# Shared expert packed over both token halves in one chunk of the expert loop, with its loads, routing rows, matmuls and chunk order

A Trainium2 kernel in raw Bass, reviewed for correctness before it was run.

## The reference

~~~python
import numpy as np
import jax
import jax.numpy as jnp
def _softmax(x, axis=-1):
    return jax.nn.softmax(x, axis=axis)
def _gelu(x):
    return jax.nn.gelu(x, approximate=True)
def _silu(x):
    return jax.nn.silu(x)
def _sigmoid(x):
    return jax.nn.sigmoid(x)
def _layernorm(x, axis=-1, eps=1e-05):
    m = jnp.mean(x, axis=axis, keepdims=True)
    v = jnp.var(x, axis=axis, keepdims=True)
    return (x - m) / jnp.sqrt(v + eps)
def _scatter_add(tgt, idx, src, axis=0):
    return tgt.at[idx].add(src)
def _segment_sum(src, seg, n):
    return jax.ops.segment_sum(src, seg, n)
kernel_name = 'mk_flamingo_gated_d2_seqx_r8_a93770'
def setup_inputs(seed: int=0):
    np.random.seed(seed)
    _w = jnp.asarray
    def _rec_inputs():
        import jax
        import jax.numpy as jnp
        _rk = jax.random.key(seed)
        x = 0.0001212 + 1 * jax.random.normal(jax.random.fold_in(_rk, 1), (4, 256, 256), jnp.float32)
        _lenS = 256 - jax.random.randint(jax.random.fold_in(_rk, 7), (4,), 0, max(1, 256 // 4) + 1, jnp.int32)
        _lenS2 = 256 - jax.random.randint(jax.random.fold_in(_rk, 8), (4,), 0, max(1, 256 // 4) + 1, jnp.int32)
        _ctx_2048P = jax.random.normal(jax.random.fold_in(_rk, 11), (4, 16, 256), jnp.float32)
        _ctx_2048c = jax.random.dirichlet(jax.random.fold_in(_rk, 511), 0.3 * jnp.ones((16,), jnp.float32), (4, 256))
        _ctx_2048t = jnp.einsum('bsk,bkd->bsd', _ctx_2048c, _ctx_2048P)
        _ctx_2048t = _ctx_2048t * jax.lax.rsqrt(jnp.mean(jnp.square(_ctx_2048t)) + 1e-12) * 0.953939
        ctx_2048 = 0.000173663 + 1.0001 * (_ctx_2048t + 0.3 * jax.random.normal(jax.random.fold_in(_rk, 611), (4, 256, 256), jnp.float32))
        _g = jax.random.normal(jax.random.fold_in(_rk, 9001), (2, 2), jnp.float32)
        _g = jnp.sign(_g) * jnp.maximum(jnp.abs(_g), 1.0) + (_g == 0) * 1.0
        g_xattn = _g[0]
        g_ffn = _g[1]
        return (x, ctx_2048, g_xattn, g_ffn)
    x, ctx_2048, g_xattn, g_ffn = _rec_inputs()
    def _L0_xattn_setup():
        import jax, jax.numpy as jnp
        import numpy as np
        B_DIM, T_DIM, C_DIM = (16, 128, 256)
        def _wkv(w, u, k, v):
            Bn, Tn, Cn = k.shape
            NEG_INF = jnp.float32(-1e+38)
            def step(carry, kv_t):
                p, q, o = carry
                kt, vt = kv_t
                no = jnp.maximum(o, u + kt)
                A = jnp.exp(o - no)
                E = jnp.exp(u + kt - no)
                y = (A * p + E * vt) / (A * q + E)
                no2 = jnp.maximum(w + o, kt)
                A2 = jnp.exp(w + o - no2)
                E2 = jnp.exp(kt - no2)
                return ((A2 * p + E2 * vt, A2 * q + E2, no2), y)
            init = (jnp.zeros((Bn, Cn), k.dtype), jnp.zeros((Bn, Cn), k.dtype), jnp.full((Bn, Cn), NEG_INF, k.dtype))
            kT = jnp.moveaxis(k, 1, 0)
            vT = jnp.moveaxis(v, 1, 0)
            _, yT = jax.lax.scan(step, init, (kT, vT))
            return jnp.moveaxis(yT, 0, 1)
        key = jax.random.key(seed)
        k1, k2, k3, k4 = jax.random.split(key, 4)
        w = -jnp.exp(jax.random.normal(k1, (C_DIM,), jnp.float32))
        u = jax.random.normal(k2, (C_DIM,), jnp.float32)
        k = jax.random.normal(k3, (B_DIM, T_DIM, C_DIM), jnp.float32)
        v = jax.random.normal(k4, (B_DIM, T_DIM, C_DIM), jnp.float32)
        return {'B': B_DIM, 'T': T_DIM, 'C': C_DIM, 'w': w, 'u': u, 'k': k, 'v': v}
    _L0_xattn_all = _L0_xattn_setup()
    _L0_xattn_in = {k: v for k, v in _L0_xattn_all.items() if k in ('w', 'u')}
    del _L0_xattn_all
    def _L0_ffn_setup():
        import jax, jax.numpy as jnp
        import numpy as np
        EPS = 1e-05
        def _quant_weight(w):
            scale = jnp.mean(jnp.abs(w)) + EPS
            wq = jnp.clip(jnp.round(w / scale), -1.0, 1.0)
            return (wq, scale)
        def _quant_act(x):
            s = jnp.max(jnp.abs(x), axis=-1, keepdims=True) / 127.0 + EPS
            xq = jnp.clip(jnp.round(x / s), -128.0, 127.0)
            return (xq, s)
        def _qlinear(x, w):
            wq, ws = _quant_weight(w)
            xq, xs = _quant_act(x)
            y = jnp.einsum('bsi,oi->bso', xq, wq)
            return y * xs * ws
        key = jax.random.key(seed)
        k1, k2, k3, k4 = jax.random.split(key, 4)
        H, I = (256, 1024)
        x = jax.random.normal(k1, (4, 512, H), dtype=jnp.float32)
        w_gate = jax.random.normal(k2, (I, H), dtype=jnp.float32) * (1.0 / np.sqrt(H))
        w_up = jax.random.normal(k3, (I, H), dtype=jnp.float32) * (1.0 / np.sqrt(H))
        w_down = jax.random.normal(k4, (H, I), dtype=jnp.float32) * (1.0 / np.sqrt(I))
        return {'x': x, 'w_gate': w_gate, 'w_up': w_up, 'w_down': w_down}
    _L0_ffn_all = _L0_ffn_setup()
    _L0_ffn_in = {k: v for k, v in _L0_ffn_all.items() if k in ('w_gate', 'w_up', 'w_down')}
    del _L0_ffn_all
    def _L1_xattn_setup():
        import jax, jax.numpy as jnp
        import numpy as np
        DIM = 256
        NHEADS = 32
        HEAD_DIM = DIM // NHEADS
        EPS = 1e-06
        def _rmsnorm(t):
            return t * jax.lax.rsqrt(jnp.mean(t * t, axis=-1, keepdims=True) + EPS)
        key = jax.random.key(seed)
        kx, kc, kq, kk, kv = jax.random.split(key, 5)
        x = jax.random.normal(kx, (2, 512, DIM), dtype=jnp.float32)
        context = jax.random.normal(kc, (2, 64, DIM), dtype=jnp.float32)
        std = 0.02
        Wq = jax.random.normal(kq, (DIM, DIM), dtype=jnp.float32) * std
        Wk = jax.random.normal(kk, (DIM, DIM), dtype=jnp.float32) * std
        Wv = jax.random.normal(kv, (DIM, DIM), dtype=jnp.float32) * std
        return {'x': x, 'context': context, 'Wq': Wq, 'Wk': Wk, 'Wv': Wv}
    _L1_xattn_all = _L1_xattn_setup()
    _L1_xattn_in = {k: v for k, v in _L1_xattn_all.items() if k in ('Wq', 'Wk', 'Wv')}
    del _L1_xattn_all
    def _L1_ffn_setup():
        import jax, jax.numpy as jnp
        import numpy as np
        H = 256
        E = 64
        I = 64
        SI = 64
        TOP_K = 8
        B, T = (2, 64)
        key = jax.random.key(seed)
        ks = jax.random.split(key, 8)
        s = 0.02
        return {'h': jax.random.normal(ks[0], (B, T, H), jnp.float32), 'gate_w': jax.random.normal(ks[1], (E, H), jnp.float32) * s, 'gu_w': jax.random.normal(ks[2], (E, 2 * I, H), jnp.float32) * s, 'dp_w': jax.random.normal(ks[3], (E, H, I), jnp.float32) * s, 'sh_gate_w': jax.random.normal(ks[4], (SI, H), jnp.float32) * s, 'sh_up_w': jax.random.normal(ks[5], (SI, H), jnp.float32) * s, 'sh_down_w': jax.random.normal(ks[6], (H, SI), jnp.float32) * s, 'sh_gate1_w': jax.random.normal(ks[7], (1, H), jnp.float32) * s}
    _L1_ffn_all = _L1_ffn_setup()
    _L1_ffn_in = {k: v for k, v in _L1_ffn_all.items() if k in ('gate_w', 'gu_w', 'dp_w', 'sh_gate_w', 'sh_up_w', 'sh_down_w', 'sh_gate1_w')}
    del _L1_ffn_all
    return {'x': x, 'ctx_2048': ctx_2048, 'g_xattn': g_xattn, 'g_ffn': g_ffn, 'L0_xattn_w': _L0_xattn_in['w'], 'L0_xattn_u': _L0_xattn_in['u'], 'L0_ffn_w_gate': _L0_ffn_in['w_gate'], 'L0_ffn_w_up': _L0_ffn_in['w_up'], 'L0_ffn_w_down': _L0_ffn_in['w_down'], 'L1_xattn_Wq': _L1_xattn_in['Wq'], 'L1_xattn_Wk': _L1_xattn_in['Wk'], 'L1_xattn_Wv': _L1_xattn_in['Wv'], 'L1_ffn_gate_w': _L1_ffn_in['gate_w'], 'L1_ffn_gu_w': _L1_ffn_in['gu_w'], 'L1_ffn_dp_w': _L1_ffn_in['dp_w'], 'L1_ffn_sh_gate_w': _L1_ffn_in['sh_gate_w'], 'L1_ffn_sh_up_w': _L1_ffn_in['sh_up_w'], 'L1_ffn_sh_down_w': _L1_ffn_in['sh_down_w'], 'L1_ffn_sh_gate1_w': _L1_ffn_in['sh_gate1_w']}
def reference(x, ctx_2048, g_xattn, g_ffn, L0_xattn_w, L0_xattn_u, L0_ffn_w_gate, L0_ffn_w_up, L0_ffn_w_down, L1_xattn_Wq, L1_xattn_Wk, L1_xattn_Wv, L1_ffn_gate_w, L1_ffn_gu_w, L1_ffn_dp_w, L1_ffn_sh_gate_w, L1_ffn_sh_up_w, L1_ffn_sh_down_w, L1_ffn_sh_gate1_w):
    import jax
    import jax.numpy as jnp
    def _L0_xattn_ref(B, T, C, w, u, k, v):
        import jax, jax.numpy as jnp
        import numpy as np
        B_DIM, T_DIM, C_DIM = (16, 128, 256)
        def _wkv(w, u, k, v):
            Bn, Tn, Cn = k.shape
            NEG_INF = jnp.float32(-1e+38)
            def step(carry, kv_t):
                p, q, o = carry
                kt, vt = kv_t
                no = jnp.maximum(o, u + kt)
                A = jnp.exp(o - no)
                E = jnp.exp(u + kt - no)
                y = (A * p + E * vt) / (A * q + E)
                no2 = jnp.maximum(w + o, kt)
                A2 = jnp.exp(w + o - no2)
                E2 = jnp.exp(kt - no2)
                return ((A2 * p + E2 * vt, A2 * q + E2, no2), y)
            init = (jnp.zeros((Bn, Cn), k.dtype), jnp.zeros((Bn, Cn), k.dtype), jnp.full((Bn, Cn), NEG_INF, k.dtype))
            kT = jnp.moveaxis(k, 1, 0)
            vT = jnp.moveaxis(v, 1, 0)
            _, yT = jax.lax.scan(step, init, (kT, vT))
            return jnp.moveaxis(yT, 0, 1)
        return _wkv(w, u, k, v)
    def _L0_ffn_ref(x, w_gate, w_up, w_down):
        import jax, jax.numpy as jnp
        import numpy as np
        EPS = 1e-05
        def _quant_weight(w):
            scale = jnp.mean(jnp.abs(w)) + EPS
            wq = jnp.clip(jnp.round(w / scale), -1.0, 1.0)
            return (wq, scale)
        def _quant_act(x):
            s = jnp.max(jnp.abs(x), axis=-1, keepdims=True) / 127.0 + EPS
            xq = jnp.clip(jnp.round(x / s), -128.0, 127.0)
            return (xq, s)
        def _qlinear(x, w):
            wq, ws = _quant_weight(w)
            xq, xs = _quant_act(x)
            y = jnp.einsum('bsi,oi->bso', xq, wq)
            return y * xs * ws
        gate = jax.nn.silu(_qlinear(x, w_gate))
        up = _qlinear(x, w_up)
        return _qlinear(gate * up, w_down)
    def _L1_xattn_ref(x, context, Wq, Wk, Wv):
        import jax, jax.numpy as jnp
        import numpy as np
        DIM = 256
        NHEADS = 32
        HEAD_DIM = DIM // NHEADS
        EPS = 1e-06
        def _rmsnorm(t):
            return t * jax.lax.rsqrt(jnp.mean(t * t, axis=-1, keepdims=True) + EPS)
        b, n, _ = x.shape
        m = context.shape[1]
        q = x @ Wq.T
        k_raw = context @ Wk.T
        v_raw = context @ Wv.T
        q = q.reshape(b, n, NHEADS, HEAD_DIM).transpose(0, 2, 1, 3)
        kv = jnp.concatenate([k_raw, v_raw], axis=-1)
        kv = kv.reshape(b, m, NHEADS, HEAD_DIM, 2)
        k = kv[..., 0].transpose(0, 2, 1, 3)
        v = kv[..., 1].transpose(0, 2, 1, 3)
        q = _rmsnorm(q)
        k = _rmsnorm(k)
        scale = HEAD_DIM ** (-0.5)
        scores = jnp.einsum('bhnd,bhmd->bhnm', q, k) * scale
        attn = jax.nn.softmax(scores, axis=-1)
        out = jnp.einsum('bhnm,bhmd->bhnd', attn, v)
        return out.transpose(0, 2, 1, 3).reshape(b, n, NHEADS * HEAD_DIM)
    def _L1_ffn_ref(h, gate_w, gu_w, dp_w, sh_gate_w, sh_up_w, sh_down_w, sh_gate1_w):
        import jax, jax.numpy as jnp
        import numpy as np
        H = 256
        E = 64
        I = 64
        SI = 64
        TOP_K = 8
        B, T = (2, 64)
        Bb, Tt, Hh = h.shape
        x = h.reshape(Bb * Tt, Hh)
        N = x.shape[0]
        logits = x @ gate_w.T
        topv, topi = jax.lax.top_k(logits, TOP_K)
        rw = jax.nn.softmax(topv.astype(jnp.float32), axis=-1).astype(x.dtype)
        W = jnp.zeros((N, E), x.dtype).at[jnp.arange(N)[:, None], topi].set(rw)
        gu = jnp.einsum('nh,eih->nei', x, gu_w)
        gate, up = (gu[..., :I], gu[..., I:])
        inter = jax.nn.silu(gate) * up
        inter_w = inter * W[:, :, None]
        out = jnp.einsum('nei,ehi->nh', inter_w, dp_w)
        sh_inter = jax.nn.silu(x @ sh_gate_w.T) * (x @ sh_up_w.T)
        sh_out = sh_inter @ sh_down_w.T
        sh_g = jax.nn.sigmoid(x @ sh_gate1_w.T)
        out = out + sh_g * sh_out
        return out.reshape(Bb, Tt, Hh)
    x = x + jnp.tanh(g_xattn[0]) * _L0_xattn_ref(4, 256, 256, L0_xattn_w, L0_xattn_u, _layernorm(x, axis=-1), ctx_2048)
    x = x + jnp.tanh(g_ffn[0]) * _L0_ffn_ref(_layernorm(x, axis=-1), L0_ffn_w_gate, L0_ffn_w_up, L0_ffn_w_down)
    x = x + jnp.tanh(g_xattn[1]) * _L1_xattn_ref(_layernorm(x, axis=-1), ctx_2048, L1_xattn_Wq, L1_xattn_Wk, L1_xattn_Wv)
    x = x + jnp.tanh(g_ffn[1]) * _L1_ffn_ref(_layernorm(x, axis=-1), L1_ffn_gate_w, L1_ffn_gu_w, L1_ffn_dp_w, L1_ffn_sh_gate_w, L1_ffn_sh_up_w, L1_ffn_sh_down_w, L1_ffn_sh_gate1_w)
    return x
_drawn_inputs = setup_inputs
def setup_inputs(seed=0):
    import zlib
    import numpy as np
    out = dict(_drawn_inputs(seed))
    spreads = {'g_ffn': (-1.0, 0.6)}
    factors = {'L1_ffn_gate_w': 8.0,
     'L1_ffn_gu_w': 8.0,
     'L1_ffn_dp_w': 8.0,
     'L1_ffn_sh_gate_w': 8.0,
     'L1_ffn_sh_up_w': 8.0,
     'L1_ffn_sh_down_w': 8.0,
     'L1_ffn_sh_gate1_w': 8.0}
    for name, (base, spread) in spreads.items():
        noise = np.random.default_rng([zlib.crc32(name.encode()), seed]).standard_normal(out[name].shape)
        drawn = base * np.exp(spread * noise) if base else spread * noise
        out[name] = jnp.asarray(drawn.astype(out[name].dtype))
    for name, factor in factors.items():
        out[name] = (out[name] * factor).astype(out[name].dtype)
    return out
~~~

## The kernel before

This version passed the check below.

Parts that the change does not touch are left out, as marked.

~~~python
from contextlib import ExitStack
import numpy as np
import concourse.bass as bass
from concourse import mybir
F32 = mybir.dt.float32
F16 = mybir.dt.float16
BF16 = mybir.dt.bfloat16
ALU = mybir.AluOpType
ACT = mybir.ActivationFunctionType
AX = mybir.AxisListType
P = 128
B, S, D = 4, 256, 256
NT = B * S
TT = NT // P
HT = TT // 2
HALF = NT // 2
DK = D // P
INNER = 1024
KI = INNER // P
HEADS, HD = 32, 8
GROUPS = HEADS // 4
E, EI = 64, 64
PAIRS = E // 2 + 1
TOPK = 8
LN_EPS = 1e-5
Q_EPS = 1e-5
RMS_EPS = 1e-6
MAGIC = 12582912.0
NEG = -1e38
EXP_LN = "natural_log_exp_and_others"
ACT_SCALE = 16.0
W_SCALE = 64.0
UNSCALE = 1.0 / (ACT_SCALE * W_SCALE)
ROUTING_SCALE = 2.0 ** -6
DOWN_UNSCALE = 1.0 / (ACT_SCALE * W_SCALE * ROUTING_SCALE * W_SCALE)
def bass_flamingo(nc, x_in, ctxT_in, wkv_in, g_in, ffn_in, proj_in, gate_in, gu_in, dp_in,
                  identf_in, identh_in, routing, out):
    with ExitStack() as stack:
        def sb(name, shape, dt=F32):
            return stack.enter_context(nc.sbuf_tensor(name, shape, dt))
        def sem(name):
            return stack.enter_context(nc.semaphore(name))
# ... lines 43 to 58 left out
        rstd = sb("rstd", [P, P])
        hH = sb("hH", [P, DK, NT], F16)
        hL = sb("hL", [P, DK, NT], F16)
        KT = sb("KT", [P, GROUPS, NT], F16)
        vaug = sb("vaug", [P, TT, HEADS, HD + 1])
# ... lines 64 to 78 left out
        def cut(region, start, words):
            return region[:, start:start + words]
        kT = cut(regA, 0, DK * NT).rearrange("p (h t) -> p h t", h=DK)
        fst = [cut(regA, 2048, 2048), cut(regA, 4096, 2048), cut(regB, 6144, 2048)]
        CH = 2 * S
# ... lines 84 to 88 left out
        QT = cut(regA, 0, 4096).bitcast(F16).rearrange("p (g t) -> p g t", g=GROUPS)
        NE = 4
        Ex = cut(regA, 6144, NE * 1024).rearrange("p (b j n) -> p b j n", b=NE, j=2)
        NO = 3
        oT = cut(regA, 10240, NO * 2048).rearrange("p (b g n) -> p b g n", b=NO, g=GROUPS)
        sgm = cut(regA, 6144, 1024).rearrange("p (b n) -> p b n", b=2)
        inter = cut(regA, 7168, 1024).rearrange("p (b n) -> p b n", b=2)
        inH = cut(regA, 8192, 512).bitcast(F16).rearrange("p (b n) -> p b n", b=2)
        inL = cut(regA, 8704, 512).bitcast(F16).rearrange("p (b n) -> p b n", b=2)
        NR = 4
        route = cut(regA, 14336, NR * HALF).rearrange("p (b n) -> p b n", b=NR)
        accS = cut(regA, 12288, 2048).rearrange("p (h t) -> p h t", h=DK)
        LG = cut(regB, 0, 320).rearrange("p (t e) -> p t e", t=HT)
# ... lines 102 to 105 left out
        NW = 8
        NS = 2
        PW = 2 * DK * P + D
        mwH = cut(regB, 2048, NW * PW // 2).bitcast(F16).rearrange("p (b n) -> p b n", b=NW)
        mwL = cut(regB, 2048 + NW * PW // 2, NW * PW // 2).bitcast(F16).rearrange("p (b n) -> p b n", b=NW)
        WT = cut(regA, 4096, HALF)
        mst = cut(regA, 4096 + HALF, NS * PW).rearrange("p (b n) -> p b n", b=NS)
        YN = cut(regB, 0, 2048).rearrange("p (h t) -> p h t", h=DK)
        fw = cut(regB, 2048, 3072).bitcast(BF16)
# ... lines 115 to 140 left out
        ps = stack.enter_context(nc.psum_tensor("ps", [P, 8 * 512], F32))
        def bank(i, n=1):
            return ps[:, 512 * i:512 * (i + n)]
        ld_x = [sem(f"ld_x{i}") for i in range(2)]
        ld_const = sem("ld_const")
        ld_ctx = sem("ld_ctx")
        ld_proj = sem("ld_proj")
        ld_ffn = [sem(f"ld_ffn{i}") for i in range(3)]
        ld_pair = [sem(f"ld_pair{i}") for i in range(NS)]
        WT_stored = sem("WT_stored")
        ld_route = [sem(f"ld_route{i}") for i in range(NR)]
# ... lines 152 to 199 left out
        hH_ready = sem("hH_ready")
        hL_ready = sem("hL_ready")
        score_done = sem("score_done")
        prob_ready = sem("prob_ready")
        pv_done = sem("pv_done")
        oT_ready = sem("oT_ready")
        o_turned = sem("o_turned")
        x3_done = sem("x3_done")
        logit_done = sem("logit_done")
        LG_ready = sem("LG_ready")
        ex_ready = sem("ex_ready")
        W_ready = sem("W_ready")
        W_turned = sem("W_turned")
        WT_ready = sem("WT_ready")
        mwH_ready = sem("mwH_ready")
        mwL_ready = sem("mwL_ready")
        egu_done = sem("egu_done")
        esilu_done = sem("esilu_done")
        et_done = sem("et_done")
        inter_ready = sem("inter_ready")
        inH_ready = sem("inH_ready")
        inL_ready = sem("inL_ready")
        edown_done = sem("edown_done")
        acc_read = sem("acc_read")
        acc_read_v = sem("acc_read_v")
        acc_turned = sem("acc_turned")
        out_ready = sem("out_ready")
        out_done = sem("out_done")
        x_rows = x_in.rearrange("(t p) d -> p t d", p=P)
        out_rows = out.rearrange("(t p) d -> p t d", p=P)
        CHUNKS = [(p, 0) for p in range(NW)] + [(p, 1) for p in range(NW)]
        CHUNKS += [(p, h) for p in range(NW, PAIRS - NW) for h in range(2)]
        CHUNKS += [(p, 0) for p in range(PAIRS - NW, PAIRS)] + [(p, 1) for p in range(PAIRS - NW, PAIRS)]
        NCH = len(CHUNKS)
        LAST_USE = [max(c for c in range(NCH) if CHUNKS[c][0] == p) for p in range(PAIRS)]
        FETCH_AT = {}
        for c in range(2, NCH + 1):
            p = NW + len(FETCH_AT)
            if p < PAIRS and LAST_USE[p - NW] <= c - 2:
                FETCH_AT[p] = c
        FETCHED = {c: p for p, c in FETCH_AT.items()}
        FIRST_DONE = max(c for c in range(NCH) if CHUNKS[c][1] == 0)
        NORM_TILES = [(0, 4), (4, 8), (0, 4), (4, 8), (0, 4), (4, 6), (6, 8), (0, 4), (4, 8)]
        FORMER = {2: 0, 3: 1, 4: 2, 5: 3, 6: 3, 7: 4, 8: 6}
        FFN_NORMS = (2, 3)
        SPLIT_NORMS = (4, 5, 6, 7, 8)
        def normed_rows(q):
            return sum(b - a for i, (a, b) in enumerate(NORM_TILES[:q]) if i not in FFN_NORMS)
        def halves_before(q):
            return DK * SPLIT_NORMS.index(q)
        VECTOR_ROWS = (8, 9)
        ROW_RUNS = [(0, 4), (4, 8), (8, 10), (10, 12), (12, 14), (14, 16)]
        BESIDE = {
            0: [("project", 10), ("stats", 5)], 1: [("project", 11), ("norm", 5)], 2: [("rows", 3), ("turn", 5)],
            3: [("split", 10), ("split", 11), ("project", 12)], 4: [("turn_rows", 10), ("project", 13)],
            5: [("turn_rows", 11), ("rows", 4)], 6: [("stats", 6), ("split", 12), ("split", 13)],
            7: [("norm", 6), ("turn_rows", 12)], 8: [("turn_rows", 13)], 9: [("turn", 6)], 10: [("project", 14)],
            11: [("project", 15)], 12: [("rows", 5)], 13: [("split", 14), ("split", 15)], 14: [("turn_rows", 14)],
            15: [("turn_rows", 15)], 16: [("heads_out", 0)], 17: [("heads_out", 1)],
            18: [("heads_out", 2)], 19: [("heads_out", 3)], 20: [("stats", 7)], 21: [("norm", 7)],
            22: [("turn", 7)], 23: [("logits", 0)], 24: [("weigh", 0)], 25: [("turn_weights", 0)],
            26: [("weights", 0)], 27: [("weights", 1), ("weights", 2)], 28: [("weights", 3), ("heads_out", 4)],
            29: [("weights", 4), ("heads_out", 5)], 30: [("weights", 5), ("weights", 6)], 31: [("weights", 7)],
        }
        BESIDE_EXPERTS = {
            0: [("heads_out", 6)], 1: [("heads_out", 7), ("stats", 8)], 2: [("norm", 8)], 3: [("turn", 8)],
            4: [("logits", 1)], 5: [("weigh", 1)], 6: [("turn_weights", 1)],
        }
        GATE_BANK = (6, 4)
        OUT_BANK = (0, 1, 4, 5)
        NG = B * GROUPS
        block = stack.enter_context(nc.Block())
        @block.sync
        def _(sp):
            for i in range(2):
                sp.dma_start(x[:, HT * i:HT * (i + 1), :], x_rows[:, HT * i:HT * (i + 1), :]).then_inc(ld_x[i], 16)
                if i == 0:
                    sp.dma_start(identf[:, :], identf_in).then_inc(ld_const, 16)
                    sp.dma_start(wkv[:, :, :], wkv_in).then_inc(ld_const, 16)
                    sp.dma_start(gates[:, :], g_in).then_inc(ld_const, 16)
                    sp.dma_start(identh[:, :], identh_in).then_inc(ld_const, 16)
            for i in range(3):
                sp.dma_start(fst[i], ffn_in[:, i, :]).then_inc(ld_ffn[i], 16)
                if i == 0:
                    sp.dma_start(ctxT[:, :, :], ctxT_in).then_inc(ld_ctx, 16)
            sp.dma_start(proj[:, :, :], proj_in).then_inc(ld_proj, 16)
            sp.dma_start(gate[:, :, :], gate_in).then_inc(ld_proj, 16)
            def load_pair(p):
                if p >= NS:
                    sp.wait_ge(mwH_ready, p - NS + 1)
                    sp.wait_ge(mwL_ready, p - NS + 1)
                sp.dma_start(mst[:, p % NS, 0:2 * DK * P], gu_in[:, p, :]).then_inc(ld_pair[p % NS], 16)
                sp.dma_start(mst[:, p % NS, 2 * DK * P:PW], dp_in[:, p, :]).then_inc(ld_pair[p % NS], 16)
            def store_routing(h):
                sp.wait_ge(WT_ready, h + 1)
                sp.dma_start(routing[:, h * HALF:(h + 1) * HALF], WT[0:E + 1, :]).then_inc(WT_stored, 16)
                sp.wait_ge(WT_stored, 16 * (h + 1))
            sp.wait_ge(x2_done, TT)
            for p in range(NS):
                load_pair(p)
            store_routing(0)
            for p in range(NS, NW + NS):
                load_pair(p)
            for c in range(NCH):
                p, h = CHUNKS[c]
                for q in range(NW + NS, PAIRS):
                    if c == FETCH_AT[q - NS] + 3:
                        load_pair(q)
                if c == NW:
                    store_routing(1)
                if c >= NR:
                    sp.wait_ge(inter_ready, c - NR + 1)
                for i in range(2):
                    row = min(2 * p + i, E)
                    sp.dma_start(route[i * EI:(i + 1) * EI, c % NR, :],
                                 routing[row:row + 1, h * HALF:(h + 1) * HALF].broadcast_to([EI, HALF])
                                 ).then_inc(ld_route[c % NR], 16)
            for h in range(2):
                sp.wait_ge(out_ready, HT * (h + 1))
                sp.dma_start(out_rows[:, HT * h:HT * (h + 1), :], x[:, HT * h:HT * (h + 1), :]).then_inc(out_done, 16)
            sp.wait_ge(out_done, 32)
        @block.gpsimd
        def _(pool):
            def clamp(m):
                pool.wait_ge(fz_ready, m + 1)
                nc.gpsimd.tensor_scalar(fst[m], fst[m], MAGIC + 1.0, MAGIC - 1.0,
                                        ALU.min, ALU.max).then_inc(fclamped, 1)
            def differences(c):
                h, s = c // 2, c % 2
                O = st["O"][:, s]
                k = kT[:, s, h * CH:(h + 1) * CH].rearrange("p (b n) -> p b n", b=2)
                view = {n: wk[n][:, s, :].rearrange("p (b n) -> p b n", b=2) for n in names}
                pool.wait_ge(scan_done, c + 1)
                nc.gpsimd.tensor_tensor(view["A2"], O[:, :, 0:S], O[:, :, 1:S + 1], ALU.subtract).then_inc(diff_done, 1)
                nc.gpsimd.tensor_tensor(view["E2"], k, O[:, :, 1:S + 1], ALU.subtract).then_inc(diff_done, 1)
                nc.gpsimd.tensor_tensor(view["A"], O[:, :, 0:S], view["NO"], ALU.subtract).then_inc(diff_done, 1)
                nc.gpsimd.tensor_tensor(view["E"], k, view["NO"], ALU.subtract).then_inc(diff_done, 1)
            def split(n):
                keys = n < TT
                pool.wait_ge(repH, n + 1)
                R = rep[:, n % 2]
                rows = kc[:, n % HT, :].rearrange("p (h d) -> p h d", h=HEADS).unsqueeze(2).broadcast_to([P, HEADS, 2, HD])
                hi, lo = (R[:, :, 0:4:2, :], R[:, :, 1:4:2, :]) if keys else (R[:, :, 0:2, :], R[:, :, 2:4, :])
                nc.gpsimd.tensor_tensor(lo, rows, hi, ALU.subtract).then_inc(repL, 1)
            for c in range(4):
                differences(c)
# ... lines 346 to 353 left out
        def _(act):
# ... lines 355 to 411 left out
            def split(n):
# ... lines 413 to 415 left out
                keys = n < TT
                dst = rep[:, n % 2, :, 0:4:2, :] if keys else rep[:, n % 2, :, 0:2, :]
                src = kc[:, n % HT, :].rearrange("p (h d) -> p h d", h=HEADS).unsqueeze(2).broadcast_to([P, HEADS, 2, HD])
                nc.scalar.copy(dst, src).then_inc(repH, 1)
            def high_halves(q, b0):
                a, b = NORM_TILES[q]
                act.wait_ge(xn_turned, q + 1)
                for k in range(DK):
                    nc.scalar.copy(hH[:, k, a * P:b * P], bank(b0 + k)[:, 0:(b - a) * P]).then_inc(hH_ready, 1)
            def tokens_to_integers(h):
                for j in range(HT):
# ... lines 427 to 430 left out
            def turned_integers(h, b0):
                act.wait_ge(xn_turned, FFN_NORMS[h] + 1)
                for k in range(DK):
                    nc.scalar.activation(xq[:, k, h * HALF:(h + 1) * HALF], bank(b0 + k), ACT.Identity,
                                         bias=magic[:, 1:2]).then_inc(xq_ready, 1)
            def ffn_silu(t):
# ... lines 437 to 458 left out
            def keys_before_steps(h):
                act.wait_ge(xn_turned, h + 1)
                for k in range(DK):
                    nc.scalar.copy(kT[:, k, h * HALF:(h + 1) * HALF], bank(2 * h + k)).then_inc(kT_ready, 1)
            keys_before_steps(0)
            abs_sum(0)
# ... lines 465 to 514 left out
                if t == 0:
                    nc.scalar.preload_act_table_set(EXP_LN)
                    first_root(HT * HEADS)
                    first_root(HT)
                    nc.scalar.preload_act_table(ACT.Silu)
                elif t == 4:
                    nc.scalar.preload_act_table_set(EXP_LN)
                    first_root(HT)
                    nc.scalar.preload_act_table(ACT.Silu)
                if t + 2 < TT:
                    ffn_silu(t + 2)
                if t == 1:
                    split(4)
                    split(5)
                elif t in (2, 3):
                    split(t + 4)
                elif t == 5:
                    high_halves(4, 0)
                elif t == 6:
                    project(8, bank(0))
                    project(9, bank(1))
            split(8)
            split(9)
            def probabilities(u):
                act.wait_ge(score_done, u + 1)
                if u >= NE:
                    act.wait_ge(pv_done, (u - NE) // 2 + 1)
                nc.scalar.activation(Ex[:, u % NE, :, :], bank(2 * (u % 2), 2).rearrange("p (j n) -> p j n", j=2),
                                     ACT.Exp, scale=float(HD) ** -0.5).then_inc(prob_ready, 1)
            def weights_high(p):
                act.wait_ge(ld_pair[p % NS], 32 * (p // NS + 1))
                if p >= NW:
                    act.wait_ge(edown_done, LAST_USE[p - NW] + 1)
                nc.scalar.activation(mwH[:, p % NW, :], mst[:, p % NS, :], ACT.Copy, scale=W_SCALE).then_inc(mwH_ready, 1)
            def beside(name, i, b0):
                if name == "project":
                    project(i, bank(6))
                elif name == "rows":
                    first_root((ROW_RUNS[i][1] - ROW_RUNS[i][0]) * HEADS)
                elif name == "split":
                    split(i)
                elif name == "norm":
                    first_root(NORM_TILES[i][1] - NORM_TILES[i][0])
                elif name == "weights":
                    weights_high(i)
                elif name == "turn":
                    high_halves(i, b0)
                elif name == "weigh":
                    act.wait_ge(LG_ready, i + 1)
                    for j in range(HT):
                        post(nc.scalar.activation(ex[:, j, :], LG[:, j, 0:E], ACT.Exp, bias=nmx[:, j:j + 1]))
                    nc.scalar.activation(ez[:, :], LG[:, :, E], ACT.Exp, scale=-1.0).then_inc(ex_ready, 1)
                elif name == "turn_weights":
                    act.wait_ge(W_turned, i + 1)
                    if i >= 1:
                        act.wait_ge(WT_stored, 16 * i)
                    nc.scalar.activation(WT[0:E + 1, :], bank(b0)[0:E + 1, :], ACT.Copy,
                                         scale=ROUTING_SCALE).then_inc(WT_ready, 1)
            for n in range(NG):
                probabilities(2 * n)
                probabilities(2 * n + 1)
                for name, i in BESIDE.get(n, ()):
                    beside(name, i, 6)
            def experts_high(d):
                if d >= 2:
                    act.wait_ge(edown_done, d - 1)
                act.wait_ge(inter_ready, d + 1)
                nc.scalar.copy(inH[:, d % 2, :], inter[:, d % 2, :]).then_inc(inH_ready, 1)
            nc.scalar.preload_act_table(ACT.Silu)
            for c in range(NCH + 1):
                if c < NCH:
                    act.wait_ge(egu_done, c + 1)
                    if c >= 2:
                        act.wait_ge(inter_ready, c - 1)
                    nc.scalar.activation(sgm[:, c % 2, :], bank(GATE_BANK[c % 2]), ACT.Silu, scale=UNSCALE).then_inc(esilu_done, 1)
                if c >= 1:
                    experts_high(c - 1)
# ... lines 592 to 599 left out
                if c == FIRST_DONE + 2:
                    act.wait_ge(edown_done, FIRST_DONE + 1)
                    for k in range(DK):
                        nc.scalar.copy(accS[:, k, 0:HALF], bank(k)).then_inc(acc_read, 1)
            act.wait_ge(edown_done, NCH)
            nc.scalar.copy(accS[:, 0, HALF:NT], bank(2)).then_inc(acc_read, 1)
        @block.vector
        def _(dve):
# ... lines 608 to 616 left out
            V = nc.vector
# ... lines 618 to 641 left out
            def norm(q, gain):
# ... lines 643 to 646 left out
                for t in range(a, b):
                    ins = V.tensor_scalar(xn[:, t, :], x[:, t, :], mv[:, t, 0:1], rstd[:, t - a:t - a + 1],
                                          ALU.subtract, ALU.mult)
                    if q in FFN_NORMS:
                        post(ins)
                    else:
                        ins.then_inc(xn_ready, 1)
            def chunk(c):
                h, s = c // 2, c % 2
                two = lambda a: a.rearrange("p (b n) -> p b n", b=2)
                return (h, s, two(kT[:, s, h * CH:(h + 1) * CH]), two(ctxT[:, s, h * CH:(h + 1) * CH]),
                        {n: two(wk[n][:, s, :]) for n in names}, {n: st[n][:, s] for n in st})
            def running_max(c):
                h, s, k, v, W, Z = chunk(c)
                dve.wait_ge(kT_ready, 2 * h + s + 1)
                if c >= 2:
                    dve.wait_ge(exp_done, 4 * (c - 1))
                wb = wkv[:, 0, s:s + 1].broadcast_to([P, S])
                for b in range(2):
                    post(V.tensor_tensor_scan(Z["O"][:, b, 1:S + 1], wb, k[:, b, :], NEG, ALU.add, ALU.max))
# ... lines 667 to 709 left out
            def rows_end(r):
# ... lines 711 to 713 left out
                for n in range(a, b):
                    rows = kc[:, n % HT, :].rearrange("p (h d) -> p h d", h=HEADS)
                    root = rstd[:, (n - a) * HEADS:(n - a + 1) * HEADS]
                    V.tensor_tensor(rows, rows, root.unsqueeze(2).broadcast_to([P, HEADS, HD]),
                                    ALU.mult).then_inc(kn_ready, 1)
                dve.wait_ge(kn_ready, b)
            def split(n):
                dve.wait_ge(repH, n + 1)
                rows = kc[:, n % HT, :].rearrange("p (h d) -> p h d", h=HEADS).unsqueeze(2).broadcast_to([P, HEADS, 2, HD])
                V.tensor_tensor(rep[:, n % 2, :, 2:4, :], rows, rep[:, n % 2, :, 0:2, :], ALU.subtract).then_inc(repL, 1)
            def turn_rows(n, src):
                dve.wait_ge(rep_turned, n + 1)
                dst = KT if n < TT else QT
                t = n % TT
                V.tensor_copy(dst[:, :, t * P:(t + 1) * P],
                              src.bitcast(F16).rearrange("p (g t) -> p g t", g=GROUPS)).then_inc(qk_ready, 1)
            def low_halves(q, b0):
                a, b = NORM_TILES[q]
                for k in range(DK):
                    dve.wait_ge(hH_ready, halves_before(q) + k + 1)
                    V.tensor_tensor(hL[:, k, a * P:b * P], bank(b0 + k)[:, 0:(b - a) * P], hH[:, k, a * P:b * P],
                                    ALU.subtract).then_inc(hL_ready, 1)
            def add_y(h):
# ... lines 737 to 930 left out
            for c in range(NCH + 1):
                d = c - 1
                if c < NCH:
                    dve.wait_ge(esilu_done, c + 1)
                    V.tensor_tensor(sgm[:, c % 2, :], bank(GATE_BANK[c % 2] + 1), sgm[:, c % 2, :], ALU.mult).then_inc(et_done, 1)
                if c >= 1:
                    dve.wait_ge(inH_ready, d + 1)
                    if d >= 2:
                        dve.wait_ge(edown_done, d - 1)
                    V.tensor_tensor(inL[:, d % 2, :], inter[:, d % 2, :], inH[:, d % 2, :], ALU.subtract).then_inc(inL_ready, 1)
                if c < NCH:
                    dve.wait_ge(et_done, c + 1)
# ... lines 943 to 948 left out
                if c == FIRST_DONE + 3:
                    experts_residual(0)
            dve.wait_ge(edown_done, NCH)
            V.tensor_copy(accS[:, 1, HALF:NT], bank(3)).then_inc(acc_read_v, 1)
            experts_residual(1)
        @block.tensor
        def _(pe):
            T = nc.tensor
            def turn_norm(q, b0):
                a, b = NORM_TILES[q]
                for t in range(a, b):
# ... lines 960 to 963 left out
                    for k in range(DK):
                        mm = T.transpose(bank(b0 + k)[:, (t - a) * P:(t - a + 1) * P], xn[:, t, k * P:(k + 1) * P], identf[:, :])
                mm.then_inc(xn_turned, 1)
            def three_pass(out_ap, wH, wL, aH, aL):
                n = 0
# ... lines 969 to 973 left out
            def project(n, dst):
                keys = n < TT
                t = n % TT
                H, L = (ctxH, ctxL) if keys else (hH, hL)
                if keys:
                    pe.wait_ge(splitL, 3)
                else:
                    q = 4 if t < HT else 5 + (t - HT) // 2
                    pe.wait_ge(hL_ready, halves_before(q) + DK)
                cols = slice(D, 3 * D) if keys else slice(0, D)
                width = 2 * D if keys else D
                three_pass(dst[:, 0:width],
                           lambda k: H[:, k, t * P:(t + 1) * P], lambda k: L[:, k, t * P:(t + 1) * P],
                           lambda k: projH[:, k, cols], lambda k: projL[:, k, cols]).then_inc(proj_done, 1)
            def turn_rows(n, dst):
                pe.wait_ge(repL, n + 1)
                for g in range(GROUPS):
                    mm = T.transpose(dst.bitcast(F16)[:, g * P:(g + 1) * P],
                                     rep[:, n % 2, 4 * g:4 * g + 4, :, :], identh[:, :])
                mm.then_inc(rep_turned, 1)
            def turn_y(h):
                pe.wait_ge(y_ready, 2 * (h + 1))
                for j in range(HT):
                    for k in range(DK):
                        t = h * HT + j
                        mm = T.transpose(bank(j // 2)[:, (j % 2) * D + k * P:(j % 2) * D + (k + 1) * P],
                                         YN[:, k, t * P:(t + 1) * P], identf[:, :])
                    mm.then_inc(y_turned, 1)
            def widen(t, w, b0):
                for n in range(2):
                    for k in range(DK):
                        mm = T.matmul(bank(b0 + n), xq[:, k, t * P:(t + 1) * P],
                                      w[:, k, n * 512:(n + 1) * 512], start=(k == 0), stop=(k == DK - 1))
                return mm
            def gate_product(t):
                if t >= 1:
# ... lines 1010 to 1015 left out
            def turn_hidden(t):
                pe.wait_ge(hz_ready, t + 1)
                for k in range(KI):
                    mm = T.transpose(bank(6 + k // 4)[:, (k % 4) * P:(k % 4 + 1) * P], fz[:, k * P:(k + 1) * P], identf[:, :])
                mm.then_inc(hz_turned, 1)
            def narrow(t):
                pe.wait_ge(hq_ready, t + 1)
                for k in range(KI):
                    mm = T.matmul(bank(6)[:, 0:D], hq[:, t % 2, k, :], fwd[:, k, :], start=(k == 0), stop=(k == KI - 1))
                mm.then_inc(down_done, 1)
            pe.wait_ge(ld_const, 64)
            turn_norm(0, 0)
            turn_norm(1, 2)
            pe.wait_ge(const_set, 1)
            pe.wait_ge(abs_done, 3)
            T.matmul(bank(7)[:, 0:3], ones[:, :], asum[:, 0:3], start=True, stop=True).then_inc(abs_summed, 1)
            pe.wait_ge(kT_ready, 4)
            turn_y(0)
# ... lines 1034 to 1094 left out
            def beside(name, i, b0):
# ... lines 1096 to 1105 left out
                elif name == "heads_out":
# ... lines 1107 to 1109 left out
                    for g in range(GROUPS):
                        mm = T.transpose(bank(b0 + g // 4)[:, (g % 4) * P:(g % 4 + 1) * P],
                                         oT[:, (i // 2) % NO, g, (i % 2) * P:(i % 2 + 1) * P], identf[:, :])
                    mm.then_inc(o_turned, 1)
                elif name == "logits":
                    take(b0, (LG_ready, i + 1))
                    pe.wait_ge(hL_ready, halves_before(7 + i) + DK)
                    for j in range(HT):
                        t = i * HT + j
                        n = 0
                        for k in range(DK):
                            for a in (hH, hL):
                                for w in (gateH, gateL):
                                    mm = T.matmul(bank(b0)[:, j * P:j * P + E + 1], a[:, k, t * P:(t + 1) * P], w[:, k, :],
                                                  start=(n == 0), stop=(n == 4 * DK - 1))
                                    n += 1
                    mm.then_inc(logit_done, 1)
                elif name == "turn_weights":
                    take(b0, (WT_ready, i + 1))
                    pe.wait_ge(W_ready, i + 1)
                    for j in range(HT):
                        mm = T.transpose(bank(b0)[0:E + 1, j * P:(j + 1) * P], Wf[:, j, :], identf[:, :])
                    mm.then_inc(W_turned, 1)
            def scores(u):
                b, g, jp = u // 16, (u // 2) % GROUPS, u % 2
                if u >= 2:
                    pe.wait_ge(prob_ready, u - 1)
                for mt in range(2):
                    for jj in range(2):
                        r = 32 * (2 * jp + jj)
                        mm = T.matmul(bank(2 * (u % 2) + jj)[:, mt * S:(mt + 1) * S],
                                      KT[r:r + 32, g, b * S + mt * P:b * S + (mt + 1) * P],
                                      QT[r:r + 32, g, b * S:(b + 1) * S], start=True, stop=True)
                mm.then_inc(score_done, 1)
            def weighted_values(n):
                b, g = n // GROUPS, n % GROUPS
                pe.wait_ge(prob_ready, 2 * n + 2)
                if n >= 2:
                    pe.wait_ge(oT_ready, n - 1)
                for mt in range(2):
                    for j in range(4):
                        u = 2 * n + j // 2
                        mm = T.matmul(bank(4 + n % 2)[32 * j:32 * j + HD + 1, 0:S], vaug[:, 2 * b + mt, 4 * g + j, :],
                                      Ex[:, u % NE, j % 2, mt * S:(mt + 1) * S], start=(mt == 0), stop=(mt == 1),
                                      skip_group_check=True)
                mm.then_inc(pv_done, 1)
            for n in range(NG + 1):
                if n % GROUPS == 0 and n < NG:
                    pe.wait_ge(qk_ready, TT + 2 * (n // GROUPS + 1))
                if n < NG:
                    scores(2 * n)
                    scores(2 * n + 1)
                if n >= 1:
                    weighted_values(n - 1)
                for name, i in BESIDE.get(n, ()):
                    beside(name, i, 6)
            def experts_in(c):
                p, h = CHUNKS[c]
                s = p % NW
                pe.wait_ge(mwH_ready, p + 1)
                pe.wait_ge(mwL_ready, p + 1)
                if h == 1:
                    pe.wait_ge(hL_ready, halves_before(8) + DK)
                if c >= 2:
                    pe.wait_ge(et_done, c - 1)
                elif c == 1:
                    pe.wait_ge(oT_ready, NG)
                else:
                    pe.wait_ge(x3_done, 6)
                for i in range(2):
                    at = lambda k: slice((i * DK + k) * P, (i * DK + k + 1) * P)
                    mm = three_pass(bank(GATE_BANK[c % 2] + i), lambda k: mwH[:, s, at(k)], lambda k: mwL[:, s, at(k)],
                                    lambda k: hH[:, k, h * HALF:(h + 1) * HALF],
                                    lambda k: hL[:, k, h * HALF:(h + 1) * HALF])
                mm.then_inc(egu_done, 1)
            def experts_out(c):
                p, h = CHUNKS[c]
                s = p % NW
                pe.wait_ge(inL_ready, c + 1)
                for k in range(DK):
                    at = slice(2 * DK * P + k * P, 2 * DK * P + (k + 1) * P)
                    for n, (w, a) in enumerate(((mwH, inH), (mwH, inL), (mwL, inH))):
                        mm = T.matmul(bank(2 * h + k), w[:, s, at], a[:, c % 2, :], start=(p == 0 and n == 0),
                                      stop=(p == PAIRS - 1 and n == 2), skip_group_check=True)
                mm.then_inc(edown_done, 1)
            def turn_sums(h):
                pe.wait_ge(acc_read, DK + h)
                for t in range(HT * h, HT * (h + 1)):
                    for k in range(DK):
                        mm = T.transpose(bank(OUT_BANK[t // 2])[:, (t % 2) * D + k * P:(t % 2) * D + (k + 1) * P],
                                         accS[:, k, t * P:(t + 1) * P], identf[:, :])
                    mm.then_inc(acc_turned, 1)
            for c in range(NCH + 2):
                if c < NCH:
                    experts_in(c)
                if c >= 2:
                    experts_out(c - 2)
                for name, i in BESIDE_EXPERTS.get(c, ()):
                    beside(name, i, 2)
                if c == FIRST_DONE + 3:
                    turn_sums(0)
            pe.wait_ge(acc_read_v, 1)
            turn_sums(1)
def kernel(x, ctx_2048, g_xattn, g_ffn, L0_xattn_w, L0_xattn_u, L0_ffn_w_gate, L0_ffn_w_up, L0_ffn_w_down,
           L1_xattn_Wq, L1_xattn_Wk, L1_xattn_Wv, L1_ffn_gate_w, L1_ffn_gu_w, L1_ffn_dp_w,
           L1_ffn_sh_gate_w, L1_ffn_sh_up_w, L1_ffn_sh_down_w, L1_ffn_sh_gate1_w):
    import concourse.bacc as _bacc
    from concourse.bass_utils import run_bass_kernel_spmd as _run
    A = np.asarray
    def rows(a):
        a = A(a)
        return a.reshape(-1, P, a.shape[-1]).transpose(1, 0, 2)
    x = A(x)
    g_x, g_f = A(g_xattn), A(g_ffn)
    gains = np.broadcast_to(np.stack([g_x[0], g_f[0], g_x[1], g_f[1]]), (P, 4))
    ffn = np.stack([rows(A(w).T).reshape(P, -1) for w in (L0_ffn_w_gate, L0_ffn_w_up, L0_ffn_w_down)], 1)
    kv = np.concatenate([A(L1_xattn_Wk), A(L1_xattn_Wv)], 0)
    proj = np.concatenate([rows(A(L1_xattn_Wq).T), rows(kv[0::2].T), rows(kv[1::2].T)], 2)
    gate = rows(np.concatenate([A(L1_ffn_gate_w), A(L1_ffn_sh_gate1_w)], 0).T)
    shared_gu = np.concatenate([A(L1_ffn_sh_gate_w), A(L1_ffn_sh_up_w)], 0)[None]
    gu = np.concatenate([A(L1_ffn_gu_w), shared_gu, np.zeros_like(shared_gu)], 0)
    gu = gu.reshape(PAIRS, 2, 2, EI, DK, P)
    gu = gu.transpose(5, 0, 2, 4, 1, 3).reshape(P, PAIRS, 2 * DK * P)
    shared_dp = A(L1_ffn_sh_down_w)[None]
    dp = np.concatenate([A(L1_ffn_dp_w), shared_dp, np.zeros_like(shared_dp)], 0)
    dp = dp.reshape(PAIRS, 2, D, EI).transpose(1, 3, 0, 2).reshape(P, PAIRS, D)
    arrays = {
        "x": x.reshape(NT, D),
        "ctxT": rows(A(ctx_2048).reshape(NT, D).T),
        "wkv": np.stack([A(L0_xattn_w).reshape(DK, P).T, A(L0_xattn_u).reshape(DK, P).T], 1),
        "g": gains,
# ... lines 1241 to 1250 left out
    args = [nc.dram_tensor(n, a.shape, mybir.dt.from_np(a.dtype), kind="ExternalInput").ap() for n, a in arrays.items()]
    args.append(nc.dram_tensor("routing_dram", (E + 1, NT), F32, kind="Internal").ap())
    args.append(nc.dram_tensor("out_0_dram", (NT, D), F32, kind="ExternalOutput").ap())
    bass_flamingo(nc, *args)
    r = _run(nc, [arrays], core_ids=[0])
    return r.results[0]["out_0_dram"].reshape(B, S, D)
~~~

## The change

The shared expert used to be the last weight pair, padded with an all-zero partner and run once per token half. Now it is position 8 of the pair order. Its weights are loaded twice, side by side, so that one chunk computes token half 0 on partitions 0 to 63 and token half 1 on partitions 64 to 127. The gate and up products use two column tiles and the down product two row tiles. This removes one of the 66 chunks and the work spent on zeros.

~~~diff
--- before.py
+++ after.py
@@ -226,10 +226,11 @@
         out_ready = sem("out_ready")
         out_done = sem("out_done")
         x_rows = x_in.rearrange("(t p) d -> p t d", p=P)
         out_rows = out.rearrange("(t p) d -> p t d", p=P)
-        CHUNKS = [(p, 0) for p in range(NW)] + [(p, 1) for p in range(NW)]
-        CHUNKS += [(p, h) for p in range(NW, PAIRS - NW) for h in range(2)]
+        SHARED = NW
+        CHUNKS = [(p, 0) for p in range(NW)] + [(p, 1) for p in range(NW)] + [(SHARED, 2)]
+        CHUNKS += [(p, h) for p in range(NW + 1, PAIRS - NW) for h in range(2)]
         CHUNKS += [(p, 0) for p in range(PAIRS - NW, PAIRS)] + [(p, 1) for p in range(PAIRS - NW, PAIRS)]
         NCH = len(CHUNKS)
         LAST_USE = [max(c for c in range(NCH) if CHUNKS[c][0] == p) for p in range(PAIRS)]
         FETCH_AT = {}
@@ -287,10 +288,19 @@
             def load_pair(p):
                 if p >= NS:
                     sp.wait_ge(mwH_ready, p - NS + 1)
                     sp.wait_ge(mwL_ready, p - NS + 1)
-                sp.dma_start(mst[:, p % NS, 0:2 * DK * P], gu_in[:, p, :]).then_inc(ld_pair[p % NS], 16)
-                sp.dma_start(mst[:, p % NS, 2 * DK * P:PW], dp_in[:, p, :]).then_inc(ld_pair[p % NS], 16)
+                if p == SHARED:
+                    to = mst[:, p % NS, 0:2 * DK * P].rearrange("p (b n) -> p b n", n=P)
+                    of = gu_in[:, PAIRS - 1, :].rearrange("p (b n) -> p b n", n=P)[:, :, 0:EI]
+                    for i in range(2):
+                        rows = slice(i * EI, (i + 1) * EI)
+                        sp.dma_start(to[:, :, rows], of).then_inc(ld_pair[p % NS], 16)
+                        sp.dma_start(mst[rows, p % NS, 2 * DK * P:PW], dp_in[0:EI, PAIRS - 1, :]).then_inc(ld_pair[p % NS], 16)
+                    return
+                q = p - (p > SHARED)
+                sp.dma_start(mst[:, p % NS, 0:2 * DK * P], gu_in[:, q, :]).then_inc(ld_pair[p % NS], 16)
+                sp.dma_start(mst[:, p % NS, 2 * DK * P:PW], dp_in[:, q, :]).then_inc(ld_pair[p % NS], 16)
             def store_routing(h):
                 sp.wait_ge(WT_ready, h + 1)
                 sp.dma_start(routing[:, h * HALF:(h + 1) * HALF], WT[0:E + 1, :]).then_inc(WT_stored, 16)
                 sp.wait_ge(WT_stored, 16 * (h + 1))
@@ -309,11 +319,11 @@
                     store_routing(1)
                 if c >= NR:
                     sp.wait_ge(inter_ready, c - NR + 1)
                 for i in range(2):
-                    row = min(2 * p + i, E)
+                    row, half = (E, i) if p == SHARED else (2 * (p - (p > SHARED)) + i, h)
                     sp.dma_start(route[i * EI:(i + 1) * EI, c % NR, :],
-                                 routing[row:row + 1, h * HALF:(h + 1) * HALF].broadcast_to([EI, HALF])
+                                 routing[row:row + 1, half * HALF:(half + 1) * HALF].broadcast_to([EI, HALF])
                                  ).then_inc(ld_route[c % NR], 16)
             for h in range(2):
                 sp.wait_ge(out_ready, HT * (h + 1))
                 sp.dma_start(out_rows[:, HT * h:HT * (h + 1), :], x[:, HT * h:HT * (h + 1), :]).then_inc(out_done, 16)
@@ -541,9 +551,9 @@
                     act.wait_ge(pv_done, (u - NE) // 2 + 1)
                 nc.scalar.activation(Ex[:, u % NE, :, :], bank(2 * (u % 2), 2).rearrange("p (j n) -> p j n", j=2),
                                      ACT.Exp, scale=float(HD) ** -0.5).then_inc(prob_ready, 1)
             def weights_high(p):
-                act.wait_ge(ld_pair[p % NS], 32 * (p // NS + 1))
+                act.wait_ge(ld_pair[p % NS], 32 * (p // NS + 1 + (p % NS == SHARED % NS and p >= SHARED)))
                 if p >= NW:
                     act.wait_ge(edown_done, LAST_USE[p - NW] + 1)
                 nc.scalar.activation(mwH[:, p % NW, :], mst[:, p % NS, :], ACT.Copy, scale=W_SCALE).then_inc(mwH_ready, 1)
             def beside(name, i, b0):
@@ -1167,9 +1177,9 @@
                 p, h = CHUNKS[c]
                 s = p % NW
                 pe.wait_ge(mwH_ready, p + 1)
                 pe.wait_ge(mwL_ready, p + 1)
-                if h == 1:
+                if h >= 1:
                     pe.wait_ge(hL_ready, halves_before(8) + DK)
                 if c >= 2:
                     pe.wait_ge(et_done, c - 1)
                 elif c == 1:
@@ -1177,16 +1187,42 @@
                 else:
                     pe.wait_ge(x3_done, 6)
                 for i in range(2):
                     at = lambda k: slice((i * DK + k) * P, (i * DK + k + 1) * P)
+                    if p == SHARED:
+                        mm = shared_in(bank(GATE_BANK[c % 2] + i), s, i)
+                        continue
                     mm = three_pass(bank(GATE_BANK[c % 2] + i), lambda k: mwH[:, s, at(k)], lambda k: mwL[:, s, at(k)],
                                     lambda k: hH[:, k, h * HALF:(h + 1) * HALF],
                                     lambda k: hL[:, k, h * HALF:(h + 1) * HALF])
                 mm.then_inc(egu_done, 1)
+            def shared_in(dst, s, i):
+                n = 0
+                for k in range(DK):
+                    for w, a in ((mwH, hH), (mwH, hL), (mwL, hH)):
+                        for half in range(2):
+                            rows = slice(half * EI, (half + 1) * EI)
+                            col = (i * DK + k) * P + half * EI
+                            mm = T.matmul(dst[rows, :], w[:, s, col:col + EI], a[:, k, half * HALF:(half + 1) * HALF],
+                                          start=(n == 0), stop=(n == 3 * DK - 1), skip_group_check=True)
+                        n += 1
+                return mm
+            def shared_out(c, s):
+                for k in range(DK):
+                    at = slice(2 * DK * P + k * P, 2 * DK * P + (k + 1) * P)
+                    for w, a in ((mwH, inH), (mwH, inL), (mwL, inH)):
+                        for half in range(2):
+                            rows = slice(half * EI, (half + 1) * EI)
+                            mm = T.matmul(bank(2 * half + k), w[rows, s, at], a[rows, c % 2, :], start=False, stop=False,
+                                          skip_group_check=True)
+                mm.then_inc(edown_done, 1)
             def experts_out(c):
                 p, h = CHUNKS[c]
                 s = p % NW
                 pe.wait_ge(inL_ready, c + 1)
+                if p == SHARED:
+                    shared_out(c, s)
+                    return
                 for k in range(DK):
                     at = slice(2 * DK * P + k * P, 2 * DK * P + (k + 1) * P)
                     for n, (w, a) in enumerate(((mwH, inH), (mwH, inL), (mwL, inH))):
                         mm = T.matmul(bank(2 * h + k), w[:, s, at], a[:, c % 2, :], start=(p == 0 and n == 0),
~~~

## The check

The check is the build for the chip, then a run in the instruction-level simulator with its race detector on. The run must end, and the outputs must be finite and agree with the reference within bounds. The ways it can end:

A. it passes
B. a data race: two accesses to the same memory (SBUF, PSUM or DRAM) that nothing orders, a PSUM bank conflict among them
C. a semaphore race: a wait that different increments can meet, or an increment or clear that is not ordered with a wait and can change what the wait sees
D. deadlock or hang: instructions wait on each other for ever, whether the build finds the cycle, the simulator stops, or the run times out
E. NaN or inf turns up in an output or on the way
F. wrong values: finite, but they differ from the reference by more than the check allows
G. a read of memory that was never written or still holds another tile's data, or an access out of bounds
H. the build refuses the kernel: no space, an operand or instruction that the hardware rules do not allow, or a check of the builder such as low-precision accumulation
I. the chip stops the program with an error

## The review, before the run

**Chunk order.** `CHUNKS` now has 8 + 8 + 1 + 32 + 16 = 65 entries, and the shared chunk is c = 16. `FIRST_DONE` is 56, the chunk (32, 0). Half 0 therefore still closes after the shared contribution, and the `FIRST_DONE + 2` and `+ 3` steps fall at 58 and 59, inside every loop. NCH is now odd, so the last chunk uses banks 6 and 7. `turn_sums(1)` writes banks 4 and 5 only after `acc_read` and `acc_read_v`, both of which follow `edown_done` = 65. Safe.

**Load counts.** Pair 8 issues four DMAs on `ld_pair[0]`. Pairs 0, 2, 4 and 6 give 128, and pair 8 brings the total to 192. `weights_high(8)` waits for 32·(4+1+1) = 192. Pair 10 gives 224 against 32·(5+1+1) = 224. Odd slots are unchanged. `load_pair(10)` waits for `mwH_ready` and `mwL_ready` of 9, so its increments cannot satisfy pair 8's wait.

**Staging contents.** The host layout is (gate/up, k, expert, EI), so columns 0:EI of each 128 block in the last pair are the shared expert. They are copied to both column halves. The down rows 0:EI go to both partition halves. The whole slot is written and the four destinations are disjoint. The column writes interleave, but existing code already does this unordered: `QT[:, :, ...]` is written while scores read other columns.

**Weight slots.** `FETCH_AT` gives pair 8 at c = 10, 15 at 17, 16 at 18, 17 at 20 and 32 at 50. First uses are 16, 29, 31, 33 and 56. Slot 0 is refilled for pair 16 only after `edown_done` reaches `LAST_USE[8]` + 1 = 17, which includes the shared chunk.

**Deadlock.** SP loads q at `FETCH_AT[q - NS] + 3`. For q = 16 that is c = 19. It needs pair 14, converted at c = 16, and `inter_ready` 15 from the preceding trip. ScalarE's c = 18 silu already needs `inter_ready` 17. No cycle found.

**Routing.** Row E is read for half i into partitions i·64 onward. Both routing halves are in DRAM, because `store_routing(1)` runs at c = 8 and waits for completion. Pairs after 8 map to rows 2(p−1)+i, ending at 62 and 63 for p = 32. There are still two DMAs per chunk, so `ld_route` counts hold.

**`shared_in`.** Each half has K = 128, M = 64 and its own 64 output partitions. `start=(n == 0)` fires once per half. The Trainium skill's PSUM page says clearing covers the bank only on the quadrants written, so half 1's start leaves half 0's sum alone. `weighted_values` already interleaves starts across quadrants this way. `n += 1` sits outside the half loop. All 128 partitions are written before `egu_done`.

**`shared_out`.** Each half has K = 64, with both operands at the same start partition. The same page warns that two row tiles must not write one bank together. Half 0 writes bank k and half 1 writes bank 2+k, so they never share one. `start=False` is right: banks 0 and 1 were opened by (0, 0) and banks 2 and 3 by (0, 1), both issued earlier. The closing stop stays on p = 32. `edown_done` and `egu_done` rise once each.

**PSUM reuse.** `experts_in(16)` waits for `et_done` 15, so chunk 14 has left banks 6 and 7. Half 1 activations are covered by `if h >= 1`.

**Numerics.** Scales are unchanged and the sum is only reordered.

**Least trusted place.** The omitted VectorE conversion of `mwL` is unchanged. If it waits on `ld_pair` itself with the old count, that wait would be ambiguous for pair 8. It must read `mwH`, so waiting on `mwH_ready` is the natural form and would cover the four loads. A second, smaller doubt is whether the builder accepts the 64-wide tiles at partition 64, although 32-wide tiles at 96 already pass.

Chances: A 88%, B 3%, C 2%, D 2%, E 0.5%, F 2%, G 0.5%, H 1.5%, I 0.5%.

Forecast: A

## The result

The version passed the check. It also gave the right result on a Trainium2 chip.

## Which parts matter

Each of these was run through the same check:

- the change without its part at lines 291 to 292 (from `sp.dma_start(mst[:, p % NS, 0:2 * DK * P], gu_in[:, p, :]).then_inc(ld`) of the kernel before: deadlocked ("DeadlockException: Deadlock detected! / simulate(): machine quiescent with 19 timeline(s) still parked — deadlock: /   core 0 I-1185: parked on SemWait { wait: SyncWait { sync_type: semaphore, id: 108, ant_name: Some("ld_pair0"), wait_mode: sem_ge_imm, wait_value: Some(192), wait_reg: None }, receive_overhead_ns: 4 }")
- the change without its part at lines 313 to 545 (from `row = min(2 * p + i, E)`) of the kernel before: was refused by the build ("IndexError: slice (Some(1024), Some(1536), None) for dimension 1 is out of range [0, 1024] for [65, 1024] /   line 1290, in kernel: bass_flamingo(nc, *args) /   line 273, in bass_flamingo: @block.sync")

## Why

The version passed, so each risky place held. Two runs with a part left out decide two of those places; the rest is read from the code.

**Load counts (run).** Pair 8 goes to slot 0 of `mst`. Pairs 0, 2, 4 and 6 raise `ld_pair[0]` to 4·32 = 128. The new branch issues four DMAs, two per `i`, and reaches 192. `weights_high(8)` waits for 32·(4 + 1 + 1) = 192.

Without the part at lines 291 to 292, pair 8 issues two DMAs and the semaphore stops at 160. The run deadlocked with a timeline parked on "ld_pair0" at 192. In code order, SP issues `load_pair(8)` before its chunk loop and comes to `load_pair(10)` only at c = 13. That call first waits for `mwH_ready` 9. The ninth `mwH_ready` increment follows the wait in `weights_high(8)`. ScalarE therefore waits for increments that only pair 10 could bring, and pair 10 waits for ScalarE.

The `+ 1` must persist for later even pairs, hence `p >= SHARED`: pair 10 brings 224 and is asked for 224. A wait of 160 for pair 8 would have let the conversion start after only part of the four loads (not run).

**Routing rows (run).** The shared chunk carries h = 2. `row, half = (E, i) if p == SHARED else ...` turns that into half 0 for the low partitions and half 1 for the high ones. Without the part at lines 313 to 545, h = 2 gives the slice 1024 to 1536 on a [65, 1024] tensor, and the build refused it. That part also contains the changed wait in `weights_high`. The refusal came first, so this run says nothing of the wait.

Both routing halves exist in time: `store_routing(1)` runs at c = 8 and waits for its store, and the shared row is read at c = 16.

**Two starts in one bank.** In `shared_in` the two halves write partitions 0 to 63 and 64 to 127 of one bank. The Trainium skill's PSUM page says a start clears only the quadrants written, so the halves do not disturb each other. `n += 1` stands outside the loop over `half`, so each half gets its own `start`. Inside that loop, half 1 would never start and would add to an earlier chunk's product (not run).

**Two row tiles.** In `shared_out` the operands sit on partitions 0 to 63 or 64 to 127, and the outputs go to `bank(2 * half + k)`. For one k the two row tiles write different banks, as the PSUM page demands. `start=False` is right because `(0, 0)` at c = 0 opened banks 0 and 1, and `(0, 1)` at c = 8 opened banks 2 and 3. Both come before c = 16. Had the shared chunk come before `(0, 1)`, that later start would have discarded half 1's shared term (not run).

**Weight slots and closing.** `LAST_USE[8]` is 16, so slot 0 is refilled for pair 16 at c = 18 after `edown_done` 17. `FIRST_DONE` is 56, so the half 0 sum is read after the shared term. `if h >= 1` repeats for h = 2 the wait for the half 1 activations, which `experts_in` first makes at c = 8.

**What is not settled.** No run isolates the order of `n`, the choice of banks, the chunk position or `h >= 1`. The conversion that raises `mwL_ready` is in lines left out; the pass shows only that it works with the new loads.

## On a chip

A simulator pass leaves open how concurrent column and row tiles behave in silicon; the PSUM page says two row tiles that write one bank and quadrant at the same time raise a collision error or give silently wrong sums. The code keeps row tiles in different banks, and the version also gave the right result on a Trainium2 chip. Nothing shown says how often it was run there.

## The review in hindsight

The forecast was right. The step that decided most was the count on `ld_pair[0]`: 128 before pair 8, 192 after it, 224 after pair 10, each set against the wait. The run without the new loads parked on exactly the 192. The review also saw that the routing rows needed the mapping from `i` to a half, and that bank and quadrant rules allow both `shared_in` and `shared_out`.

One remark was weaker than the rest. For the interleaved column writes into `mst` the review rightly said that the four destinations are disjoint, then leaned on the precedent that code elsewhere writes `QT` by columns while scores read other columns. The direct reading is the stronger ground: the four destinations in `load_pair` do not overlap, and the wait for 192 in `weights_high(8)` covers them all. The two named doubts, the unseen `mwL` conversion and 64-wide tiles at partition 64, were fair to keep open and the pass closed both.

## What to carry to other kernels

When one item in a stream issues more DMAs than its neighbours, recount the semaphore for that item and for every later one on the same slot; the load and the wait must change together, or the wait may never be met or may be met too early. When an index gains a new value, such as a half numbered 2, look up every slice and comparison that uses it. When a full-width matmul is cut into tiles, check starts per bank and quadrant, and give row tiles that may run at the same time separate banks, as the PSUM page requires.
